# A change to a kernel

A Trainium2 kernel in raw Bass. Each change is traced through the code before it is run; then its result is given, and at the end why.

## The inputs

From the reference program:

~~~python
kernel_name = 'mk_sandwich_d2_jaxref_r8_66e998'
~~~

The reference program's inputs, by name, type and shape:

~~~text
L0_attn_x: float32 [4, 512, 256]
L0_attn_Wq: float32 [256, 256]
L0_attn_Wk: float32 [64, 256]
L0_attn_Wv: float32 [64, 256]
L0_attn_Wo: float32 [256, 256]
L0_ffn_gate_w: float32 [704, 256]
L0_ffn_up_w: float32 [704, 256]
L0_ffn_down_w: float32 [256, 704]
L0_ffn_gate_s: float32 [704]
L0_ffn_up_s: float32 [704]
L0_ffn_down_s: float32 [256]
L1_attn_ln1_w: float32 [256]
L1_attn_ln1_b: float32 [256]
L1_attn_ln2_w: float32 [256]
L1_attn_ln2_b: float32 [256]
L1_attn_tm_k: float32 [1, 1, 256]
L1_attn_tm_v: float32 [1, 1, 256]
L1_attn_tm_r: float32 [1, 1, 256]
L1_attn_time_decay: float32 [256]
L1_attn_time_first: float32 [256]
L1_attn_Wk: float32 [256, 256]
L1_attn_Wv: float32 [256, 256]
L1_attn_Wr: float32 [256, 256]
L1_attn_Wo: float32 [256, 256]
L1_attn_cm_k: float32 [1, 1, 256]
L1_attn_cm_r: float32 [1, 1, 256]
L1_attn_Wck: float32 [1024, 256]
L1_attn_Wcv: float32 [256, 1024]
L1_attn_Wcr: float32 [256, 256]
L1_ffn_gate_w: float32 [32, 256]
L1_ffn_bias: float32 [32]
L1_ffn_w_gate: float32 [32, 128, 256]
L1_ffn_w_up: float32 [32, 128, 256]
L1_ffn_w_down: float32 [32, 256, 128]
L1_ffn_sg: float32 [128, 256]
L1_ffn_su: float32 [128, 256]
L1_ffn_sd: float32 [256, 128]
~~~

## The kernel

This version passes the check below. Parts that the changes do not touch are left out, as marked.

~~~python
from contextlib import ExitStack
import numpy as np
import concourse.bass as bass
from concourse import mybir
ALU = mybir.AluOpType
ACT = mybir.ActivationFunctionType
AX = mybir.AxisListType
F32 = mybir.dt.float32
BF16 = mybir.dt.bfloat16
U32 = mybir.dt.uint32
P = 128
B, T, C = 4, 512, 256
NT = T // P
NC = C // P
HQ, HKV, D = 32, 8, 8
GROUP = HQ // HKV
INTER = 704
NI = (INTER + P - 1) // P
ILAST = INTER - (NI - 1) * P
FFN = 1024
NF = FFN // P
E, TOPK, CAP, EI = 32, 6, 96, 128
SLOTS = E * CAP
TILES = B * NT
EPS = 1e-5
SCALE = D ** -0.5
NEG = -1e30
BIG = 3e38
N_LOADS = 7
AHEAD, WIDE = 8, 4
OOB = float(1 << 20)
ROW = C + 1 + E
NACC = 4
EARLY = 24
NSLOT = 20
RUNS = ((0, 0, 3), (24, 1, 2), (40, 2, 1))
ROWS = 6 * D
REGION = T + 384 + 256 + 128
OFFSETS = {0: 0, 1: 512, 3: 896, 2: 1024}
OWN = 1024
class Count:
    def __init__(self, sem):
        self.sem, self.base, self.sum = sem, 0, 0
    def up(self, n=1):
        self.sum += n
        return self.sem, n
    def to(self, n):
        return self.sem, self.base + n
def linked(eng, count):
    def link(ins):
        ins.then_inc(*count.up())
        eng.wait_ge(count.sem, count.sum)
    return link
def flat(t):
    return t.rearrange("p a n -> p (a n)")
def as_tokens(t):
    return flat(t).rearrange("p (j c) -> p j c", c=C)
class Scratch:
    def __init__(self, tensor):
        self.t, self.at = tensor, 0
    def cut(self, shape, dt=F32):
        n = int(np.prod(shape[1:])) // (1 if dt == F32 else 2)
        v = self.t[:, self.at:self.at + n]
        self.at += n
        if dt != F32:
            v = v.bitcast(dt)
        dims = " ".join("abcd"[:len(shape) - 1])
        return v.rearrange(f"p ({dims}) -> p {dims}", **dict(zip("abcd", shape[1:]))) if len(shape) > 2 else v
def transformer(nc, a, d, out, later):
    with ExitStack() as ctx:
        def sb(name, shape, dt=F32):
            return ctx.enter_context(nc.sbuf_tensor(name, shape, dt))
        sems = []
        def sem(name):
            sems.append(Count(ctx.enter_context(nc.semaphore(name))))
            return sems[-1]
        WQK = HKV * D
# ... lines 78 to 99 left out
        NVEC = 11
# ... lines 101 to 108 left out
        NPB = 6
# ... lines 110 to 164 left out
        before = sb("before", [P, NT + 1, E], BF16)
        free4, free5 = Scratch(flat(wkv[4])), Scratch(flat(wkv[5]))
        TE = [P, NT, E]
# ... lines 168 to 170 left out
        psum = ctx.enter_context(nc.psum_tensor("psum", [P, 8, 512], F32))
# ... lines 172 to 175 left out
        WE = [P, NC * 2 * EI + C]
# ... lines 177 to 179 left out
        BATCH = [P, NT, C]
# ... lines 181 to 194 left out
        experts_in = [ctx.enter_context(nc.semaphore(f"experts_in{n}")) for n in range(E // 4)]
        def load_experts(sp, group):
            for e in range(4 * group, 4 * group + 4):
                sp.dma_start(slots_of[e % NSLOT], a["we"][e]).then_inc(experts_in[group], 16)
        N_LATER = 19 + 1 + NACC
# ... lines 200 to 203 left out
        stacks_set = sem("stacks_set")
        ones_in = sem("ones_in")
        exp_set = sem("exp_set")
        mhalf_set, vaug_set, empty_set = sem("mhalf_set"), sem("vaug_set"), sem("empty_set")
        def first_loads(sp):
# ... lines 209 to 220 left out
            for par in range(2):
                row = 64 * par + ROWS
                sp.dma_start(flat(kst[row:row + 2, par, :, :]), ones).then_inc(*ones_in.up(16))
        def first_columns(act):
            act.wait_ge(*wq_in.to(16))
            for k in range(NC):
                for w0 in (0, C):
                    act.activation(wq[:, k, w0:w0 + C].rearrange("p (i x j) -> p i x j", i=2, x=2 * D),
                                   wq_rows[:, k, w0:w0 + C].rearrange("p (j i x) -> p i x j", i=2, x=2 * D), ACT.Copy)
                ins = act.activation(wq[:, k, 2 * C:].rearrange("p (w d g) -> p w d g", w=2, d=D),
                                     wq_rows[:, k, 2 * C:].rearrange("p (w g d) -> p w d g", w=2, d=D), ACT.Copy)
            ins.then_inc(*wq_set.up(1))
        def first_fills(pool):
            pool.memset(mhalf[:], -0.5).then_inc(*mhalf_set.up(1))
            pool.memset(vaug[:], 1.0).then_inc(*vaug_set.up(1))
            pool.memset(ones, 1.0).then_inc(*ones_set.up(1))
            pool.memset(hBT[:, :, 0:1], 0.0)
            pool.memset(pp[:, :, 0:1], -1e38)
            pool.memset(aa[:, :, 0:1], 0.0)
            pool.memset(bb[:, :, 0:1], 0.0)
            pool.memset(seen[:], 0.0)
# ... lines 242 to 254 left out
        def load_later(sp):
            full = (NI - 1) * P
            loads = [(tile[:], a[name].rearrange("(k p) n -> p k n", p=P)) for tile, name in (
                (wo0, "wo0"), (wgate, "wgate"), (wup, "wup"), (wk1, "wk1"), (wv1, "wv1"), (wr1, "wr1"), (wo1, "wo1"),
                (wck, "wck"), (wcv, "wcv"), (wcr, "wcr"), (wrt, "wrt"), (wsg, "wsg"), (wsu, "wsu"))]
            loads += [(wdown[:, 0:NI - 1, :], a["wdown"][0:full].rearrange("(k p) n -> p k n", p=P)),
                      (wdown[0:ILAST, NI - 1, :], a["wdown"][full:INTER]), (wsd[:], a["wsd"]),
                      (ds[:], a["ds"].partition_broadcast(P)), (biasr[:], a["bias"].partition_broadcast(P)),
                      (slotb[:], a["slotb"])]
            for to, src in loads:
                sp.dma_start(to, src).then_inc(later, 16)
            assert len(loads) + 1 + NACC == N_LATER
        def empty_tables(sp):
            def repeated(src, n):
                return src.rearrange("p (o c) -> p o c", o=1).broadcast_to([P, n, src.shape[1]])
            sp.dma_start(d["slots"].rearrange("(k p) c -> p k c", p=P), repeated(flat(x2[:])[:, 0:ROW], SLOTS // P))\
                .then_inc(later, 16)
            sp.dma_start(d["acc"][0][TILES * P:], x2[:, 2, :]).then_inc(later, 16)
            for i in range(1, NACC):
                sp.dma_start(d["acc"][i].rearrange("(k p) c -> p k c", p=P), repeated(x2[:, 2, :], TILES + 1)).then_inc(later, 16)
        A_link, B_link = sem("A_link"), sem("B_link")
        A_in = sem("A_in")
        A_again = sem("A_again")
        B_x3 = sem("B_x3")
        P_var, P_rs = sem("P_var"), sem("P_rs")
        A_var, A_rs = sem("A_var"), sem("A_rs")
        A_h = sem("A_h")
        A_mm = sem("A_mm")
        A_hT = sem("A_hT")
        A_qk = sem("A_qk")
        A_vaug = sem("A_vaug")
        A_rest = sem("A_rest")
        A_cast = sem("A_cast")
        A_parts = sem("A_parts")
        parts_out = sem("parts_out")
        stack_in = sem("stack_in")
        mx_mm, mx_rd = sem("mx_mm"), sem("mx_rd")
        nm_t, nm_s = sem("nm_t"), sem("nm_s")
        nm_out, nm_in = sem("nm_out"), sem("nm_in")
        sc_mm, sc_exp, sc_msk = sem("sc_mm"), sem("sc_exp"), sem("sc_msk")
        pv_mm, pv_rd = sem("pv_mm"), sem("pv_rd")
        ho_out = [sem(f"ho_out{i}") for i in range(2)]
        att_in = sem("att_in")
        den_in, A_rden = sem("den_in"), sem("A_rden")
        rden_out, rden_in = sem("rden_out"), sem("rden_in")
        A_att = sem("A_att")
        A_wo, A_done = sem("A_wo"), sem("A_done")
        A_next = sem("A_next")
        B_var, B_rs = sem("B_var"), sem("B_rs")
        B_h = sem("B_h")
        B_mm = sem("B_mm")
        B_gate, B_hid = sem("B_gate"), sem("B_hid")
        B_down, B_wo, B_cv = sem("B_down"), sem("B_wo"), sem("B_cv")
        B_sg, B_su = sem("B_sg"), sem("B_su")
        B_sc = sem("B_sc")
        B_hT = sem("B_hT")
        B_xs = sem("B_xs")
        B_arg = sem("B_arg")
        B_kv, B_ev = sem("B_kv"), sem("B_ev")
        B_rwkv = sem("B_rwkv")
        B_kf = sem("B_kf")
        B_si = sem("B_si")
        B_x6 = sem("B_x6")
        B_lg = sem("B_lg")
        B_sh = sem("B_sh")
        B_out = sem("B_out")
        C_v = sem("C_v")
        C_s = sem("C_s")
        C_abs, C_log, C_plus = sem("C_abs"), sem("C_log"), sem("C_plus")
        C_mask, C_pos = sem("C_mask"), sem("C_pos")
        C_read = sem("C_read")
        C_idx, C_put = sem("C_idx"), sem("C_put")
        def bank(n):
            return psum[:, 6 + n % 2, :]
        S_GU, S_K, S_V, S_R, S_EXP, S_KF, S_CR, S_SG = 0, 12, 14, 16, 18, 22, 30, 32
        F_T1, F_GU, F_DOWN, F_T2, F_K, F_V, F_R, F_WO, F_T3, F_CK, F_CR, F_CV, F_T4, F_SG, F_SU, F_LG, F_SD = \
            0, 2, 14, 16, 18, 20, 22, 24, 26, 28, 36, 38, 40, 42, 43, 44, 46
        read_off = {}
        for k in range(2):
            for n, (f, at) in enumerate(((F_T1, 0), (F_T2, 2), (F_T3, 4), (F_T4, 6))):
                read_off[f + k] = (B_hT, at + k + 1)
            for f, at in ((F_K, S_K), (F_V, S_V), (F_R, S_R), (F_CR, S_CR)):
                read_off[f + k] = (B_sc, at + k + 1)
            for f, by in ((F_DOWN, B_down), (F_WO, B_wo), (F_CV, B_cv), (F_LG, B_lg), (F_SD, B_sh)):
                read_off[f + k] = (by, k + 1)
        for m in range(NI):
            read_off[F_GU + 2 * m] = (B_gate, m + 1)
            read_off[F_GU + 2 * m + 1] = (B_sc, S_GU + 2 * m + 2)
        for f in range(NF):
            read_off[F_CK + f] = (B_sc, S_KF + f + 1)
        read_off[F_SG], read_off[F_SU] = (B_sg, 1), (B_su, 1)
        def norm_sums(dve, link, src, st, tiles=range(NT)):
            for j in tiles:
                ins = dve.bn_stats(st[:, j, :], src[:, j, :])
            link(ins)
        def norm_stats(dve, link, src, st, mv, ve, var, summed=False, tiles=range(NT)):
            if not summed:
                norm_sums(dve, link, src, st, tiles)
            for j in tiles:
                ins = dve.bn_aggr(mv[:, j, :], st[:, j, :])
            link(ins)
            at = slice(tiles[0], tiles[-1] + 1)
            dve.tensor_scalar(ve[:, at], mv[:, at, 1], EPS, None, ALU.add).then_inc(*var.up(1))
        def norm_apply(dve, out, src, mv, rs, tiles=range(NT)):
            for j in tiles:
                ins = dve.tensor_scalar(out[:, j, :], src[:, j, :], mv[:, j, 0:1], rs[:, j:j + 1],
                                        ALU.subtract, ALU.mult)
            return ins
        def iteration(project=None, attend=None, bB=None, doC=False, last=False):
            doP, doA, doB = project is not None, attend is not None, bB is not None
            delay = bB == B - 1
            shared = last or doB and not delay
            f_sg, s_sg = (0, 0) if last else (F_SG, S_SG)
            f_su, f_lg, f_sd = f_sg + 1, F_SG if delay else F_LG, 2 if last else F_SD
            free = dict(read_off)
            free.update({f_sg: (B_sg, 1), f_su: (B_su, 1)})
            STEPS, PAIRS = NT * HQ // 2, HQ // 2
            N_DOWN = NT * NI
            DOWN_FROM, DOWN_AFTER = 28, 12
            V_LAG = 12
            RANKS = 12
            LAGS = {"t2": 3, "k": 5, "v": 7, "r": 9, "args": (8, 8, 10, 11)}
            if True:
                @block.sync
                def _(sp):
                    if delay:
                        sp.wait_ge(*A_done.to(0))
                        for group in range(NSLOT // 4):
                            load_experts(sp, group)
                    if project == 0:
                        first_loads(sp)
                    elif doP:
                        sp.dma_start(hA[:], a["x"][bass.ds(project, 1)].rearrange("o (j p) c -> p (o j) c", p=P)).then_inc(*A_in.up(16))
                    if attend == 0:
                        sp.wait_ge(*empty_set.to(0))
                        empty_tables(sp)
                    if doA:
                        sp.wait_ge(*nm_s.to(1))
                        sp.dma_start(d["negmax"].rearrange("s i h t -> (i h) s t"), nmparts[:]).then_inc(*nm_out.up(16))
                        sp.wait_ge(*nm_out.to(16))
                        for par in range(2):
                            for s in range(2):
                                row = 64 * par + ROWS + s
                                src = d["negmax"][s].rearrange("i (j two) t -> two j i t", two=2)[par:par + 1]
                                sp.dma_start(qst[row:row + 1, :, :].rearrange("p j (i t) -> p j i t", t=P), src)\
                                    .then_inc(*nm_in.up(16))
                        for g in range(HKV):
                            sp.wait_ge(*pv_rd.to(g + 1))
                            sp.dma_start(d["heads"][g], hout[:, g % 2, :]).then_inc(*ho_out[g % 2].up(16))
                        if doB:
                            sp.wait_ge(*B_x3.to(1))
                        else:
                            sp.wait_ge(later, 16 * N_LATER)
                        sp.dma_start(x2[:], a["x"][bass.ds(attend, 1)].rearrange("o (j p) c -> p (o j) c", p=P)).then_inc(*A_again.up(16))
                        for i in range(2):
                            sp.wait_ge(*ho_out[i].to(16 * HKV // 2))
                        sums = d["heads"].rearrange("g (q r) t -> g q r t", r=32)
                        for g in range(HKV):
                            sp.dma_start(den[16 * g:16 * g + 16, :],
                                         sums[g, :, D, :].rearrange("q (b t) -> q b t", b=4)).then_inc(*den_in.up(16))
                        for g in range(HKV):
                            rows = slice(32 * (g % 4), 32 * (g % 4) + 32)
                            sp.dma_start(attT[rows, g // 4, :], sums[g, :, 0:D, :]).then_inc(*att_in.up(16))
                        sp.wait_ge(*A_rden.to(1))
                        sp.dma_start(d["rden"].rearrange("h (b t) -> (h b) t", b=4), den).then_inc(*rden_out.up(16))
                        sp.wait_ge(*rden_out.to(16))
                        for k in range(NC):
                            sp.dma_start(rdenb[:, k, :],
                                         d["rden"].rearrange("(h o) t -> h o t", o=1)[16 * k:16 * k + 16].broadcast_to([16, D, T]))\
                                .then_inc(*rden_in.up(16))
                    if doP:
                        sp.wait_ge(*A_parts.to(1))
                        for par in range(2):
                            sp.dma_start(d["qparts"][par].rearrange("s x n -> x s n"),
                                         qparts[64 * par:64 * par + 64].rearrange("p s k t -> p s (k t)")).then_inc(*parts_out.up(16))
                        sp.wait_ge(*A_parts.to(2))
                        sp.dma_start(d["kparts"].rearrange("s x t -> x s t"), kparts).then_inc(*parts_out.up(16))
                        sp.wait_ge(*parts_out.to(16 * 3))
                        for par in range(2):
                            for row, part, n in RUNS:
                                rows = slice(64 * par + row, 64 * par + row + D * n)
                                src = d["kparts"][part:part + n].rearrange("s (d g) t -> (s d) (g t)", d=D)
                                sp.dma_start(flat(kst[rows, par, :, :]), src).then_inc(*stack_in.up(16))
                                src = d["qparts"][par, 0:n].rearrange("s (d j) n -> (s d) (j n)", d=D)
                                sp.dma_start(flat(qst[rows, :, :]), src).then_inc(*stack_in.up(16))
                        if project == 0:
                            load_later(sp)
                            sp.wait_ge(*ones_in.to(32))
                    if doB:
                        sp.wait_ge(*B_x6.to(2))
                        sp.dma_start(d["x6"][bass.ds(bB * NT, NT)].rearrange("j p c -> p j c"), x3[:]).then_inc(*B_out.up(16))
                    if shared:
                        sp.wait_ge(*B_sh.to(2))
                        sp.dma_start(d["acc"][0][(B - 1 if last else bB) * T:((B - 1 if last else bB) + 1) * T]
                                     .rearrange("(j p) c -> p j c", p=P), as_tokens(wkv[0])).then_inc(*B_out.up(16))
                    if last:
                        sp.wait_ge(*B_out.to(16))
                @block.tensor
                def _(pe):
                    def fill(n):
                        if n >= 2:
                            pe.wait_ge(*free[n - 2][0].to(free[n - 2][1]))
                        else:
                            pe.wait_ge(*B_lg.to(0))
                            pe.wait_ge(*B_sh.to(0))
                        return bank(n)
                    def transposed(n, m, src=hB):
                        if m:
                            pe.wait_ge(*B_h.to(m))
                        else:
                            pe.wait_ge(*A_next.to(0))
                        for k in range(NC):
                            to = fill(n + k)
                            for j in range(NT):
                                ins = pe.transpose(to[:, j * P:(j + 1) * P], src[:, j, k * P:(k + 1) * P], ident[:])
                            ins.then_inc(*B_mm.up(1))
                    def channels(n, w, rows, cols, src, kt=NC):
                        to = fill(n)
                        for k in range(kt):
                            ins = pe.matmul(to[0:rows, :], w[:, k, cols:cols + rows], src[:, k, :],
                                            start=(k == 0), stop=(k == kt - 1))
                        ins.then_inc(*B_mm.up(1))
                    def gate_up_product(m, part):
                        cols = P if m < NI - 1 else ILAST
                        up, k = divmod(part, 2)
                        n, w = F_GU + 2 * m + up, (wgate, wup)[up]
                        to = fill(n) if k == 0 else bank(n)
                        ins = pe.matmul(to[0:cols, :], w[:, k, m * P:m * P + cols], hT[:, k, :], start=(k == 0), stop=(k == 1))
                        if k == 1:
                            ins.then_inc(*B_mm.up(1))
                    def down_product(i):
                        j, k = divmod(i, NI)
                        n = F_DOWN + j // 2
                        if i == 0:
                            pe.wait_ge(*B_hid.to(NI))
                        to = fill(n) if j % 2 == 0 and k == 0 else bank(n)
                        end = P if k < NI - 1 else ILAST
                        ins = pe.matmul(to[:, (j % 2) * C:(j % 2 + 1) * C], big[0:end, k, j * P:(j + 1) * P], wdown[0:end, k, :],
                                        start=(k == 0), stop=(k == NI - 1))
                        if j % 2 and k == NI - 1:
                            ins.then_inc(*B_mm.up(1))
                    def tokens(n, src, w, kt, width=C, last=P):
                        for half in range(2):
                            to = fill(n + half)
                            for j in range(2):
                                at = (2 * half + j) * P
                                for k in range(kt):
                                    rows = last if k == kt - 1 else P
                                    ins = pe.matmul(to[:, j * width:(j + 1) * width], src[0:rows, k, at:at + P],
                                                    w[0:rows, k, :], start=(k == 0), stop=(k == kt - 1))
                            ins.then_inc(*B_mm.up(1))
                    def project_to(to, w0, m):
                        for k in range(NC):
                            ins = pe.matmul(psum[0:m, to, :], wq[:, k, w0:w0 + m], hAT[:, k, :],
                                            start=(k == 0), stop=(k == NC - 1))
                        return ins
                    def project_queries():
                        if project == 0:
                            pe.wait_ge(*ident_in.to(16))
                            pe.wait_ge(*wq_set.to(1))
                        pe.wait_ge(*A_h.to(1))
                        if doA:
                            pe.wait_ge(*sc_exp.to(3 * PAIRS))
                        for k in range(NC):
                            for j in range(NT):
                                ins = pe.transpose(psum[:, k, j * P:(j + 1) * P], hA[:, j, k * P:(k + 1) * P], ident[:])
                            ins.then_inc(*A_mm.up(1))
                        pe.wait_ge(*A_hT.to(2))
                        for i in range(NC):
                            ins = project_to(2 + i, i * P, P)
                        ins.then_inc(*A_mm.up(1))
                        for i in range(NC):
                            ins = project_to(i, C + i * P, P)
                        ins.then_inc(*A_mm.up(1))
                    def project_keys():
                        project_to(4, 2 * C, WQK).then_inc(*A_mm.up(1))
                        if doA:
                            pe.wait_ge(*pv_rd.to(HKV))
                        project_to(5, 2 * C + WQK, WQK).then_inc(*A_mm.up(1))
                        pe.wait_ge(*A_qk.to(1))
                        if project == 0:
                            pe.wait_ge(*w_in.to(16 * N_LOADS))
                        for j in range(NT):
                            for k in range(NC):
                                ins = pe.matmul(psum[:, 2, j * WQK:(j + 1) * WQK], hAT[:, k, j * P:(j + 1) * P],
                                                wv0[:, k, :], start=(k == 0), stop=(k == NC - 1))
                        ins.then_inc(*A_mm.up(1))
                    def ranks():
                        pe.wait_ge(*C_mask.to(1))
                        pe.matmul(psum[:, 0, 2 * P:2 * P + (NT + 1) * E], trib[:, 1, :], flat(before[:]), start=True, stop=True)
                        pe.matmul(psum[:, 0, 2 * P:2 * P + NT * E], trib[:, 0, :], flat(mask_b[:]), start=False, stop=True,
                                  skip_group_check=True).then_inc(*C_pos.up(1))
                    def scores_for_max(s):
                        j, i = s // NT, s % NT
                        if s == 0:
                            pe.wait_ge(*stack_in.to(0))
                            pe.wait_ge(*A_vaug.to(0))
                            pe.wait_ge(*A_done.to(0))
                        if s >= 3:
                            pe.wait_ge(*mx_rd.to(s - 2))
                        if s == RANKS and doC:
                            ranks()
                        if s == RANKS + 3 and doC:
                            pe.wait_ge(*C_read.to(2))
                        for par in range(2):
                            to = 2 * (s % 3) + par
                            pe.matmul(psum[:, to, 0:(i + 1) * P], qst[:, j, i * P:(i + 1) * P],
                                      kst[:, par, j // 2, 0:(i + 1) * P], start=True, stop=True)
                            ins = pe.matmul(psum[:, to, i * P:(i + 1) * P], identb[:], causal[:], start=False, stop=True,
                                            skip_group_check=True)
                        ins.then_inc(*mx_mm.up(1))
                    def scores(m):
                        for par in range(2):
                            if m:
                                pe.wait_ge(*sc_exp.to(3 * (m - 1) + par + 1))
                            for i in (0, 1, 3):
                                at = 1024 * par + OFFSETS[i]
                                ins = pe.matmul(pflat[:, at:at + T - i * P], kst[:, par, m // 2, i * P:(i + 1) * P],
                                                qst[:, m, i * P:T], start=True, stop=True)
                            ins.then_inc(*sc_mm.up(1))
                        if m:
                            pe.wait_ge(*sc_exp.to(3 * m))
                        for par in range(2):
                            ins = pe.matmul(psum[:, 4, 2 * P * par:2 * P * (par + 1)], kst[:, par, m // 2, 2 * P:3 * P],
                                            qst[:, m, 2 * P:T], start=True, stop=True)
                        ins.then_inc(*sc_mm.up(1))
                    def values(g):
                        if g:
                            pe.wait_ge(*pv_rd.to(g))
                        for i in range(NT):
                            if i in (0, 2):
                                pe.wait_ge(*sc_msk.to(8 * g + 6 + i))
                            for q in range(GROUP):
                                h = g * GROUP + q
                                at = OFFSETS[i]
                                ins = pe.matmul(psum[32 * q:32 * q + 32, 5, i * P:T], vaug[:, i, g, :],
                                                probs[:, h % NPB, at:at + T - i * P], start=(i == 0), stop=True,
                                                skip_group_check=True)
                        ins.then_inc(*pv_mm.up(1))
                    hT = hBT[:, :, 1:T + 1]
                    def shared_gate_up():
                        channels(f_sg, wsg, P, 0, hT)
                        channels(f_su, wsu, P, 0, hT)
                    if last:
                        shared_gate_up()
                    if doB:
                        transposed(F_T1, 0)
                        pe.wait_ge(*B_hT.to(2))
                    for s in range(STEPS):
                        if doA:
                            scores_for_max(s)
                        elif doC and s == RANKS:
                            ranks()
                        if doB and s < 4 * NI:
                            gate_up_product(s // 4, s % 4)
                        elif doB and s >= DOWN_FROM:
                            n = N_DOWN - DOWN_AFTER
                            for i in range(n):
                                if s == DOWN_FROM + i * (STEPS - DOWN_FROM) // n:
                                    down_product(i)
                    if doA:
                        pe.wait_ge(*mx_rd.to(STEPS))
                        pe.transpose(psum[:, 4, 0:P], negmax[:].rearrange("p i h -> p (i h)"), ident[:]).then_inc(*nm_t.up(1))
                    if doB:
                        for i in range(N_DOWN - DOWN_AFTER, N_DOWN):
                            down_product(i)
                    if doA:
                        pe.wait_ge(*nm_in.to(64))
                    for m in range(PAIRS):
                        if doA:
                            scores(m)
                            if m % 2 == 0 and m:
                                values(m // 2 - 1)
                        if doB:
                            if m == LAGS["t2"]:
                                transposed(F_T2, 1)
                            for i, (n, w, at) in enumerate(((F_K, wk1, "k"), (F_V, wv1, "v"), (F_R, wr1, "r"))):
                                if m == LAGS[at]:
                                    pe.wait_ge(*B_xs.to(i + 1))
                                    for k in range(NC):
                                        channels(n + k, w, P, k * P, wkv[1 + i])
                    if doA:
                        values(HKV - 1)
                    if doB:
                        pe.wait_ge(*B_rwkv.to(1))
                        tokens(F_WO, wkv[0], wo1, NC)
                    if doP:
                        project_queries()
                    if doB:
                        transposed(F_T3, 2)
                    if doP:
                        project_keys()
                    if doB:
                        pe.wait_ge(*B_xs.to(4))
                        for f in range(NF):
                            channels(F_CK + f, wck, P, f * P, wkv[4])
                        pe.wait_ge(*B_xs.to(5))
                        tokens(F_CR, wkv[5], wcr, NC)
                    if doB:
                        pe.wait_ge(*B_kf.to(NF))
                        tokens(F_CV, big, wcv, NF)
                    if doA:
                        pe.wait_ge(*A_att.to(1))
                        if not doB:
                            pe.wait_ge(later, 16 * N_LATER)
                        if doP:
                            pe.wait_ge(*A_qk.to(2))
                        for j in range(NT):
                            for k in range(NC):
                                ins = pe.matmul(psum[:, j // 2, (j % 2) * C:(j % 2 + 1) * C], attT[:, k, j * P:(j + 1) * P],
                                                wo0[:, k, :], start=(k == 0), stop=(k == NC - 1))
                        ins.then_inc(*A_wo.up(1))
                    if doB:
                        transposed(F_T4, 3, routed)
                        pe.wait_ge(*B_hT.to(8))
                        if shared:
                            shared_gate_up()
                        tokens(f_lg, hT, wrt, NC, width=E)
                    if shared:
                        pe.wait_ge(*B_si.to(1))
                        tokens(f_sd, wkv[3][:, 0:1, :], wsd[:].rearrange("p (o c) -> p o c", o=1), 1)
                @block.scalar
                def _(act):
                    def transposed(n, w=None, b=None):
                        for k in range(NC):
                            act.wait_ge(*B_mm.to(n + k + 1))
                            if w is None:
                                act.activation(hBT[:, k, 1:T + 1], bank(n + k), ACT.Copy).then_inc(*B_hT.up(1))
                            else:
                                act.activation(hBT[:, k, 1:T + 1], bank(n + k), ACT.Identity, scale=vecs[:, w, k:k + 1],
                                               bias=vecs[:, b, k:k + 1]).then_inc(*B_hT.up(1))
                    def read(n, out, func=ACT.Copy, scale=1.0, rows=P):
                        act.wait_ge(*B_mm.to(n + 1))
                        act.activation(out, bank(n)[0:rows, :], func, scale=scale).then_inc(*B_sc.up(1))
                    def read_values(g):
                        act.wait_ge(*pv_mm.to(g + 1))
                        if g >= 2:
                            act.wait_ge(*ho_out[g % 2].to(16 * (g // 2)))
                        act.activation(hout[:, g % 2, :], psum[:, 5, :], ACT.Copy).then_inc(*pv_rd.up(1))
                    def pair_exps(m):
                        at = 2 * m % NPB
                        if 2 * m >= NPB:
                            act.wait_ge(*pv_mm.to((2 * m - NPB) // GROUP + 1))
                        for par in range(2):
                            act.wait_ge(*sc_mm.to(3 * m + par + 1))
                            act.activation(probs[:, at + par, 0:OWN], pflat[:, 1024 * par:1024 * par + OWN], ACT.Exp,
                                           scale=SCALE).then_inc(*sc_exp.up(1))
                        act.wait_ge(*sc_mm.to(3 * m + 3))
                        act.activation(probs[:, at:at + 2, OWN:REGION], psum[:, 4, :].rearrange("p (h t) -> p h t", h=2),
                                       ACT.Exp, scale=SCALE).then_inc(*sc_exp.up(1))
                    def cast(n, out, src):
                        act.wait_ge(*A_rest.to(n))
                        act.activation(out, src, ACT.Copy).then_inc(*A_cast.up(1))
                    if project == 0:
                        first_columns(act)
                    if doB:
                        transposed(F_T1)
                    if doC:
                        act.wait_ge(*C_abs.to(1))
                        act.activation(a1, a0, ACT.Exp, scale=-1.0).then_inc(*C_s.up(1))
                        act.wait_ge(*C_log.to(1))
                        act.activation(a0, a2, ACT.Ln).then_inc(*C_s.up(1))
                    for m in range(NI):
                        if m == 1 and doC:
                            act.wait_ge(*C_plus.to(1))
                            act.activation(score, a0, ACT.Sqrt).then_inc(*C_s.up(1))
                        if doB:
                            rows = P if m < NI - 1 else ILAST
                            g, u = F_GU + 2 * m, F_GU + 2 * m + 1
                            if m >= 2:
                                act.wait_ge(*B_gate.to(m - 1))
                            else:
                                act.wait_ge(*B_hT.to(2))
                            read(g, th[0:rows, m % 2, :], ACT.Tanh, ghalf[0:rows, m:m + 1], rows)
                            if m >= 2:
                                act.wait_ge(*B_hid.to(m - 1))
                            read(u, ut[0:rows, m % 2, :], scale=gus[0:rows, m:m + 1], rows=rows)
                    for m in range(PAIRS):
                        if doA:
                            pair_exps(m)
                            if m % 2 and m > 1:
                                read_values(m // 2 - 1)
                        if doB:
                            if m == LAGS["t2"]:
                                transposed(F_T2, LN1W, LN1B)
                            if m == LAGS["k"]:
                                for k in range(NC):
                                    read(F_K + k, wkv[4][:, k, :])
                            if m == LAGS["v"]:
                                for k in range(NC):
                                    read(F_V + k, wkv[5][:, k, :])
                            if m == LAGS["r"]:
                                for k in range(NC):
                                    read(F_R + k, th[:, k, :], ACT.Tanh, 0.5)
                            for i, t in enumerate((0, 1, 3, 2)):
                                if m == LAGS["args"][i]:
# ... lines 751 to 787 left out
                    def deviations(var, n, rs_sem, ve, rs, at=slice(0, NT)):
                        pool.wait_ge(*var.to(n))
                        pool.tensor_tensor(rs[:, at], ve[:, at], mhalf[:, at], ALU.pow).then_inc(*rs_sem.up(1))
                    def devB(*ns):
                        for n in ns if doB else ():
                            deviations(B_var, n, B_rs, ve2 if n == 3 else veB, rs2 if n == 3 else rsB)
                    def mask(m):
                        for part in range(2):
                            for par in range(2):
                                h = 2 * m % NPB + par
                                if part == 0:
                                    pool.wait_ge(*sc_exp.to(3 * m + par + 1))
                                    blocks = probs[:, h, 0:1024].rearrange("p (a t) -> p a t", t=512)[:, :, 0:P]
                                else:
                                    pool.wait_ge(*sc_exp.to(3 * m + 3))
                                    blocks = probs[:, h, 896:1152].rearrange("p (a t) -> p a t", t=P)
                                pool.affine_select(out=blocks, in_=blocks, compare_op=ALU.is_ge, fill=0.0, base=0,
                                                   pattern=[[0, 2], [1, P]], channel_multiplier=-1).then_inc(*sc_msk.up(1))
                    def hidden(m):
                        rows = P if m < NI - 1 else ILAST
                        pool.wait_ge(*B_gate.to(m + 1))
                        pool.wait_ge(*B_sc.to(S_GU + 2 * m + 2))
                        pool.tensor_tensor(big[0:rows, m, :], big[0:rows, m, :], ut[0:rows, m % 2, :], ALU.mult).then_inc(*B_hid.up(1))
                    def put_rows(first, last):
                        if first == 0:
                            pool.wait_ge(*C_idx.to(1))
                        for n in range(first, last):
                            i, k = divmod(n, TOPK)
                            pool.indirect_dma_start(
                                out=d["slots"], out_offset=bass.IndirectOffsetOnAxis(ap=idx[:, i * 8 + k:i * 8 + k + 1], axis=0),
                                in_=routed[:, i, :], in_offset=None, bounds_check=SLOTS - 1, oob_is_err=False)\
                                .then_inc(*C_put.up(16))
# ... lines 820 to 852 left out
                def _(dve):
                    linkA, link, linkC = linked(dve, A_link), linked(dve, B_link), linked(dve, C_v)
                    norms = [0]
                    def half_sums(src, half):
                        norm_sums(dve, link, src, stB, range(2 * half, 2 * half + 2))
                    def norm_twice(once, twice, src):
                        norms[0] += 2
                        norm_stats(dve, link, src, stB, mvB, veB, B_var)
                        dve.wait_ge(*B_var.to(norms[0] - 1))
                        link(dve.reciprocal(ve2[:], veB[:]))
                        link(dve.tensor_tensor(ve2[:], ve2[:], mvB[:, :, 1], ALU.mult))
                        dve.tensor_scalar(ve2[:], ve2[:], EPS, None, ALU.add).then_inc(*B_var.up(1))
                        dve.wait_ge(*B_rs.to(norms[0] - 1))
                        norm_apply(dve, once, src, mvB, rsB)
                        dve.wait_ge(*B_rs.to(norms[0]))
                        link(dve.tensor_tensor(rs2[:], rs2[:], rsB[:], ALU.mult))
                        return norm_apply(dve, twice, src, mvB, rs2)
                    def norm(out, src, summed=False, tiles=range(NT)):
                        norms[0] += 1
                        norm_stats(dve, link, src, stB, mvB, veB, B_var, summed, tiles)
                        dve.wait_ge(*B_rs.to(norms[0]))
                        return norm_apply(dve, out, src, mvB, rsB, tiles)
                    def two(t, half):
                        return t[:, 2 * half:2 * half + 2, :]
                    def banks(n):
                        return bank(n).rearrange("p (j c) -> p j c", c=C)
                    def rotate_queries():
                        cos = rope[:, 0:1, :].broadcast_to([P, NC, T])
                        sin = rope[:, 1:2, :].broadcast_to([P, NC, T])
                        dve.wait_ge(*A_mm.to(3))
                        dve.tensor_tensor(r1[:], psum[:, 2:4, :], cos, ALU.mult).then_inc(*A_qk.up(1))
                        dve.wait_ge(*A_mm.to(4))
                        dve.tensor_tensor(r2[:], psum[:, 0:2, :], sin, ALU.mult).then_inc(*A_qk.up(1))
                        dve.wait_ge(*A_qk.to(2))
                        dve.tensor_tensor(r1[:], r1[:], r2[:], ALU.add).then_inc(*A_rest.up(1))
                    def rotate_keys():
                        dve.wait_ge(*A_mm.to(5))
                        dve.tensor_tensor(kr1, psum[0:WQK, 4, :], rope[0:WQK, 0, :], ALU.mult).then_inc(*A_qk.up(1))
                        dve.wait_ge(*A_mm.to(6))
                        dve.tensor_tensor(kr2, psum[0:WQK, 5, :], rope[0:WQK, 1, :], ALU.mult).then_inc(*A_qk.up(1))
                        dve.wait_ge(*A_qk.to(4))
                        dve.tensor_tensor(kr1, kr1, kr2, ALU.add).then_inc(*A_rest.up(1))
                    def split():
                        dve.wait_ge(*A_cast.to(1))
                        dve.tensor_tensor(r2[:], r1[:], qparts[:, 0], ALU.subtract).then_inc(*A_rest.up(1))
                        dve.wait_ge(*A_cast.to(2))
                        dve.wait_ge(*A_rest.to(2))
                        dve.tensor_tensor(kr2, kr1, kparts[:, 2], ALU.subtract).then_inc(*A_rest.up(1))
                        dve.wait_ge(*A_cast.to(3))
                        dve.wait_ge(*A_rest.to(3))
                        dve.tensor_tensor(qparts[:, 2], r2[:], qparts[:, 1], ALU.subtract).then_inc(*A_parts.up(1))
                        dve.wait_ge(*A_cast.to(4))
                        dve.wait_ge(*A_rest.to(4))
                        dve.tensor_tensor(kparts[:, 0], kr2, kparts[:, 1], ALU.subtract).then_inc(*A_parts.up(1))
                    def invert_sums():
                        dve.wait_ge(*den_in.to(16 * HKV))
                        dve.reciprocal(den, den).then_inc(*A_rden.up(1))
                    def maximum(s):
                        j, i = s // NT, s % NT
                        dve.wait_ge(*mx_mm.to(s + 1))
                        to = 2 * (s % 3)
                        dve.tensor_reduce(negmax[:, i, 2 * j:2 * j + 2], psum[:, to:to + 2, 0:(i + 1) * P], AX.X,
                                          ALU.max, negate=True).then_inc(*mx_rd.up(1))
                    def gate(m):
                        if m == 0:
                            dve.wait_ge(*B_out.to(0))
                        rows = P if m < NI - 1 else ILAST
                        dve.wait_ge(*B_sc.to(S_GU + 2 * m + 1))
                        dve.scalar_tensor_tensor(big[0:rows, m, :], th[0:rows, m % 2, :], 1.0, bank(F_GU + 2 * m)[0:rows, :],
                                                 ALU.add, ALU.mult).then_inc(*B_gate.up(1))
                    def mixtures(diff, outs):
                        link(dve.tensor_tensor(diff, hBT[:, :, 1:T + 1], hBT[:, :, 0:T], ALU.subtract))
                        for out, vec in outs:
                            for k in range(NC):
                                ins = dve.scalar_tensor_tensor(out[:, k, :], diff[:, k, :], vecs[:, vec, k:k + 1],
                                                               hBT[:, k, 0:T], ALU.mult, ALU.add)
                            ins.then_inc(*B_xs.up(1))
                    def swiglu_out():
                        for half in range(2):
                            n = F_DOWN + half
                            dve.wait_ge(*B_mm.to(n + 1))
                            dve.tensor_tensor(two(hB, half), banks(n), ds[:].rearrange("p (o c) -> p o c", o=1)
                                              .broadcast_to([P, 2, C]), ALU.mult).then_inc(*B_down.up(1))
                            dve.wait_ge(*B_down.to(half + 1))
                            half_sums(hB, half)
                        link(norm(hB, hB, summed=True))
                        dve.tensor_tensor(x3[:], x2[:], hB[:], ALU.add).then_inc(*B_x3.up(1))
                        dve.wait_ge(*B_x3.to(1))
                    def project_norm():
                        dve.wait_ge(*(A_in if project else x_in).to(16))
                        norm_stats(dve, linkA, hA, stP, mvP, veP, P_var)
                        dve.wait_ge(*P_rs.to(1))
                        norm_apply(dve, hA, hA, mvP, rsP).then_inc(*A_h.up(1))
# ... lines 946 to 1016 left out
                    def route_start():
                        dve.scalar_tensor_tensor(a0, lg[:], -1.0, lg[:], ALU.mult, ALU.max).then_inc(*C_abs.up(1))
                        linkC(dve.memset(before[:, 0, :], 0.0))
                        linkC(dve.memset(sel[:, :, E:E + 2], BIG))
# ... lines 1021 to 1075 left out
                    def shared_hidden():
                        dve.wait_ge(*B_sc.to(s_sg + 1))
                        si = wkv[3][:, 0, :]
                        dve.scalar_tensor_tensor(si, th[:, 0, :], 1.0, bank(f_sg), ALU.add, ALU.mult).then_inc(*B_sg.up(1))
                        dve.wait_ge(*B_sg.to(1))
                        dve.wait_ge(*B_mm.to(f_su + 1))
                        dve.scalar_tensor_tensor(si, si, 0.5, bank(f_su), ALU.mult, ALU.mult).then_inc(*B_su.up(1))
                        dve.wait_ge(*B_su.to(1))
                        dve.tensor_scalar(si, si, 10.0, -10.0, ALU.min, ALU.max).then_inc(*B_si.up(1))
                    def logits():
                        for half in range(2):
                            n = f_lg + half
                            dve.wait_ge(*B_mm.to(n + 1))
                            dve.tensor_copy(two(lg, half), bank(n)[:, 0:2 * E].rearrange("p (j c) -> p j c", c=E))\
                                .then_inc(*B_lg.up(1))
# ... lines 1091 to 1152 left out
                    if doA:
                        norm(hB, x2).then_inc(*A_next.up(1))
            for count in sems:
                count.base = count.sum
# ... lines 1157 to 1165 left out
def experts_and_sum(nc, a, d, out, ident, ps, tiles, e_in, load_experts):
    xs, xT, the, hid, hidT, wt, idx, ye, x6, we, acc = (tiles[n] for n in (
        "xs", "xT", "the", "hid", "hidT", "wt", "idx", "ye", "x6", "we", "parts"))
    with ExitStack() as ctx:
        def sem(name):
            return ctx.enter_context(nc.semaphore(name))
# ... lines 1172 to 1187 left out
        def groups(p):
            return [range(AHEAD * p + g, AHEAD * p + g + WIDE) for g in range(0, AHEAD, WIDE)]
        def banks(e):
            return 2 * (e % WIDE), 2 * (e % WIDE) + 1
        def chain(e):
            return e % NACC if e < EARLY else e % 2
        def puts(c, before):
            return sum(chain(e) == c for e in range(before))
        def batch(g):
            return slice(g * NT, (g + 1) * NT)
        ALL = [group for p in range(E // AHEAD) for group in groups(p)]
# ... lines 1199 to 1201 left out
            def load_rows(e):
                sp.dma_start(xs[:, e % AHEAD, :], table[e, :, 0:C + 1]).then_inc(x_in[e % AHEAD], 16)
            def load_weights(e):
                sp.dma_start(wt[:, e % AHEAD:e % AHEAD + 1], table[e, :, e + C + 1:e + C + 2], allow_slow_non_contiguous=True)\
                    .then_inc(w_in[e % AHEAD], 16)
# ... lines 1207 to 1240 left out
            def transpose_rows(group):
                for e in group:
                    pe.wait_ge(x_in[e % AHEAD], 16 * (e // AHEAD + 1))
                    pe.wait_ge(e_hTs, e + 1)
                    for k in range(NC):
                        ins = pe.transpose(ps[:, banks(e)[0], k * CAP:(k + 1) * CAP], xs[:, e % AHEAD, k * P:(k + 1) * P],
                                           ident[0:CAP, 0:CAP])
                    ins.then_inc(e_xt, 1)
# ... lines 1249 to 1271 left out
            def copy_rows(group):
                for e in group:
                    act.wait_ge(e_xt, e + 1)
                    act.activation(xT[:, e % AHEAD, :], ps[:, banks(e)[0], 0:NC * CAP], ACT.Copy).then_inc(e_xTs, 1)
# ... lines 1276 to 1316 left out
            def sums(g):
                dve.wait_ge(c_in[g], 32)
                total = acc[0][g]
                link(dve.tensor_tensor(total, total, acc[1][g], ALU.add))
                link(dve.tensor_tensor(total, total, acc[2][g], ALU.add))
                for j in range(NT):
                    ins = dve.bn_stats(st[:, g * NT + j, :], total[:, j, :])
                link(ins)
                for j in range(NT):
                    ins = dve.bn_aggr(mv[:, g * NT + j, :], st[:, g * NT + j, :])
                link(ins)
                dve.tensor_scalar(ve[:, batch(g)], mv[:, batch(g), 1], EPS, None, ALU.add).then_inc(c_var, 1)
            def shift(g):
                dve.wait_ge(c_rs, g + 1)
                dve.scalar_tensor_tensor(mr[:, batch(g)], mv[:, batch(g), 0], -1.0, rs[:, batch(g)], ALU.mult, ALU.mult).then_inc(c_mr, 1)
# ... lines 1332 to 1368 left out
def build(nc, a, out):
    def dram(name, shape, dt=F32):
        return nc.dram_tensor(name, shape, dt).ap()
    d = {
        "qparts": dram("qparts_d", [2, 3, C // 4, 2 * T], BF16), "kparts": dram("kparts_d", [3, HKV * D, T], BF16),
        "negmax": dram("negmax_d", [2, NT, HQ, P], BF16), "heads": dram("heads_d", [HKV, P, T]), "rden": dram("rden_d", [HQ, T]),
        "x6": dram("x6_d", [TILES, P, C]), "slots": dram("slots_d", [SLOTS, ROW]),
        "acc": [dram(f"acc{i}_d", [(TILES + 1) * P, C]) for i in range(NACC)],
    }
    with ExitStack() as ctx:
        later = ctx.enter_context(nc.semaphore("later"))
        transformer(nc, a, d, out.rearrange("b (j p) c -> p (b j) c", p=P), later)
def kernel(**inputs):
# ... lines 1382 to 1385 left out
    def turned(w):
        return np.ascontiguousarray(np.swapaxes(w, -1, -2))
    def by_channel(v, n):
        full = np.zeros(n * P, v.dtype)
        full[:v.size] = v.reshape(-1)
        return full.reshape(n, P).T
# ... lines 1392 to 1422 left out
    a = {k[3:]: nc.dram_tensor(k, v.shape, mybir.dt.from_np(v.dtype), kind="ExternalInput").ap() for k, v in arrays.items()}
    out = nc.dram_tensor("out", (B, T, C), F32, kind="ExternalOutput").ap()
# ... lines 1425 to 1428 left out
~~~

## The check

Each version is built for the chip and then run in the instruction-level simulator with its race detector on. The run must end, and the outputs must be finite and agree with the reference within bounds. A version can fail by a data race, a semaphore race, a deadlock, NaN or inf, wrong values, a read of memory that it has not written, or a refusal by the build. The simulator fills memory that was never written with NaN and refuses most reads of bytes that still belong to an earlier tile.

## Change 1, to the kernel above

~~~diff
--- before.py
+++ after.py
@@ -462,7 +462,7 @@
                         if m:
                             pe.wait_ge(*B_h.to(m))
                         else:
-                            pe.wait_ge(*A_next.to(0))
+                            pass
                         for k in range(NC):
                             to = fill(n + k)
                             for j in range(NT):
~~~

### Trace

1. The diff has one hunk, in the PE helper `transposed(n, m, src=hB)`. For `m == 0` it replaces `pe.wait_ge(*A_next.to(0))` by `pass`. It touches SBUF tensor `hB`, semaphore `A_next`, and the PSUM banks that `bank(n)` and `bank(n + 1)` name. No shape, index or increment is altered.

2. Which calls take the changed branch? T2, T3 and T4 pass `m` = 1, 2, 3 and keep `B_h.to(m)`. Only `transposed(F_T1, 0)` has `m == 0`, under `if doB:`, ahead of the `for s in range(STEPS)` loop. It uses `src = hB` and n = 0 and 1, so banks 6 and 7. It issues 8 transposes: 2 channel halves by 4 token tiles, reading all of `hB`.

3. Who writes those bytes? The closing lines of the DVE part are `if doA: norm(hB, x2).then_inc(*A_next.up(1))`. `norm` ends in `norm_apply`, four `tensor_scalar` writes of `hB[:, j, :]`, and the last carries the increment. Then `count.base = count.sum` runs for every count. If attend 0 is the first such iteration, `A_next.base` is 1 afterwards, and the removed line meant `A_next >= 1`. For the next batch it meant `A_next >= 2`. It was therefore a wait on the write made at the end of the preceding iteration.

4. Does `fill` supply the same order? For n = 0 and 1 it issues `pe.wait_ge(*B_lg.to(0))` and `pe.wait_ge(*B_sh.to(0))`. Before the first iteration with `doB`, no B work with logits or shared output has run, so `B_lg` and `B_sh` have base 0. Both waits are met at once. In a later iteration `B_lg` has base 2 per finished batch and comes from `logits()`. Those increments belong to evacuations of banks 6 and 7; the final `norm(hB, x2)` is the last printed DVE statement, after them. Neither count says that `norm_apply` has finished. This candidate does not close the question.

5. Could an earlier PE instruction have waited long enough? In the iteration without B, PE ends with `A_att.to(1)`, `later`, `A_qk.to(2)` if projecting, then 16 matmuls with `wo0`, ending in `A_wo.up(1)`. The residual in `x2` needs that product, and `norm(hB, x2)` needs `x2`; the `A_wo` consumer is in left-out lines, but the producer side is plain: the normalised rows depend on an attention output which PE itself has only just issued. PE then goes straight to the transposes. No PE wait lies between `A_wo` and them except the two met ones (for a `last` iteration, `doB` is not the matter).

6. Could a later wait repair it? `pe.wait_ge(*B_hT.to(2))` comes after the transposes and is satisfied by ACT, whose `transposed(F_T1)` waits only for `B_mm.to(1)` and `B_mm.to(2)`, produced by these very transposes. `scores_for_max` waits on `A_done.to(0)` at s = 0, again after. The read has already occurred.

7. Is there a barrier between iterations? `iteration` attaches its parts to a `block` made elsewhere, and the printed code carries waits such as `sp.wait_ge(*A_done.to(0))` at an iteration's start, which order across iterations explicitly. The printed lines show no barrier. The Trainium skill's architecture page states that engines run independent instruction streams and synchronise only through semaphores, so the DVE write and the PE read are unordered.

8. What would be read? After the `wo0` products DVE must evacuate PSUM, add, run `bn_stats`, `bn_aggr`, wait for Pool's `pow` through `B_rs`, then write four tiles. PE reaches the read far sooner. For batch 0 the printed lines show no earlier writer of `hB`, so the contents may be NaN fill; for later batches they are stale values from the previous batch. The unordered pair is PE reads `hB[:, j, k*P:(k+1)*P]` against DVE writes `hB[:, j, :]`.

9. PSUM side: banks 6 and 7 are still guarded by the `B_lg` and `B_sh` waits, and attention uses banks 0 to 5. No bank conflict follows from the removal. `A_next` increments remain without this waiter, which creates no deadlock.

10. Weighing: the missing order on `hB` is certain on every schedule at the first batch and recurs for each one. NaN or wrong values are consequences of that same unordered read, and with the race detector on, the read and write pair is the likelier first report. The forecast is a data race on `hB` between the T1 transposes and the closing norm.

Verdict before the run: it fails with a data race (chance of passing: 3 in 100).

### Result

The version produced NaN or inf.

~~~text
NonfiniteError: psum has 65536 nan elements, 100%
~~~

## Why change 1 failed

Another version passed the same check. Against the failing version:

~~~diff
--- before.py
+++ after.py
@@ -462,7 +462,7 @@
                         if m:
                             pe.wait_ge(*B_h.to(m))
                         else:
-                            pass
+                            pe.wait_ge(*A_next.to(0))
                         for k in range(NC):
                             to = fill(n + k)
                             for j in range(NT):
@@ -547,6 +547,7 @@
                     def scores_for_max(s):
                         j, i = s // NT, s % NT
                         if s == 0:
+                            pe.wait_ge(*ones_in.to(0))
                             pe.wait_ge(*stack_in.to(0))
                             pe.wait_ge(*A_vaug.to(0))
                             pe.wait_ge(*A_done.to(0))
~~~

The removed `pe.wait_ge(*A_next.to(0))` was the only printed PE wait that tied the T1 transposes to `norm(hB, x2).then_inc(*A_next.up(1))`, the last DVE work of the preceding iteration. After issuing the `wo0` products, PE meets only `B_lg.to(0)` and `B_sh.to(0)`, both zero before the first B iteration. It then reads `hB` while DVE still has the residual, the statistics and Pool's `pow` to get through.

For the first batch no printed line writes `hB` earlier, so the fill is NaN. Four transposes of 128 by 128 fill bank 6 with 128 × 512 = 65536 elements. That is the message's count and 100%. One transpose writes 16384, so the reporting access is likely ACT's whole-bank read `act.activation(hBT[:, k, 1:T + 1], bank(n + k), ACT.Copy)`, released by `B_mm.to(1)`. The message names neither instruction nor bank.

The deciding rule comes from code and message: a PE transpose that reads never-written bytes before the producer's increment gets the fill. Hunk 1 restores the order and cures the fault. Hunk 2 adds `ones_in.to(0)` in `scores_for_max`, a wait on SP's loads of `ones`, which says nothing of `norm(hB, x2)`, so it cannot be the cure.

A chip would be harmed: the Trainium skill's architecture page says engines synchronise only through semaphores, so PE would transpose stale bytes. Not run on a chip.

The trace in hindsight. The cause was found; the form was wrong. Step 10 chose the race because "the read and write pair is the likelier first report". It assumed, unchecked, that the detector speaks before the NaN check. Step 8 already held the opposite evidence: PE reads `hB` long before `norm_apply` writes it, and nothing printed writes it earlier. A pair can be reported only once its second access is reached, whereas the NaN is met as soon as ACT reads bank 6, after `B_mm.to(1)`. Between that read and the DVE write stand `bn_stats`, `bn_aggr` and the wait on `B_rs`. Following the transposes into ACT, as step 6 did for the semaphores only, would have shown the NaN arriving first. That the detector would report the pair later is likely, not run.

Step 8's "may be NaN fill" was too weak for the printed lines. Step 5 miscounts: the `wo0` product is 4 token tiles times 2 channel halves, 8 matmuls and not 16, which does not touch its argument. The rest of steps 2 to 7 and 9 holds on recount.

To carry over. When a removed wait guarded the first write of a buffer and the early read is a PE transpose, compare when that read's consumer runs with when the late write runs: if the consumer comes well before, the NaN fill is likely to be reported ahead of the race.
